# A change to a kernel

A Trainium2 kernel in raw Bass. Each change is traced through the code before it is run; then its result is given, and at the end why.

## The inputs

The reference program's inputs, by name, type and shape:

~~~text
L0_attn_x: float32 [4, 256, 256]
L0_attn_Wq: float32 [256, 256]
L0_attn_bq: float32 [256]
L0_attn_Wk: float32 [256, 256]
L0_attn_bk: float32 [256]
L0_attn_Wv: float32 [256, 256]
L0_attn_bv: float32 [256]
L0_attn_Wo: float32 [256, 256]
L0_attn_bo: float32 [256]
L0_ffn_router_weight: float32 [64, 256]
L0_ffn_gate_up_proj: float32 [64, 256, 192]
L0_ffn_down_proj: float32 [64, 96, 256]
L0_c: float32 [4, 256]
L0_wmod: float32 [256, 1536]
~~~

## The kernel

This version passes the check below. Parts that the changes do not touch are left out, as marked.

~~~python
import concourse.bass as bass
from concourse import mybir
from contextlib import ExitStack
def adaln_moe_program(nc, x, wqkvT, bias, woT, routerT, gate_up, down, cond, wmod,
                      rope, consts, token_ids, out):
    FP32, BF16, FP16 = mybir.dt.float32, mybir.dt.bfloat16, mybir.dt.float16
    I32, U32 = mybir.dt.int32, mybir.dt.uint32
    ACT, ALU, AX = mybir.ActivationFunctionType, mybir.AluOpType, mybir.AxisListType
    B, S, H = x.shape
    P = 128
    TPB = S // P
    HC = H // P
    NH = 16
    D = H // NH
    E, _, GU = gate_up.shape
    I = GU // 2
    K = 8
    CAP = 128
    TOK = B * S
    SLOTS = E * CAP
    ROW = H + 4
    NACC = 4
    ACCROWS = TOK + CAP
    EW = HC * (GU + 1) + H
    EARLY = 32
    GRP = 8
    SCALE = 1.0 / float(D) ** 0.5
    EPS = 1e-5
    FAR = -3.0e38
# ... lines 30 to 36 stand in the diff
            return ctx.enter_context(nc.sbuf_tensor(name, shape, dt))
        def sem(name):
            return ctx.enter_context(nc.semaphore(name))
        arena = sb("arena", [P, E * EW])
        x_sb = sb("x_sb", [P, B * TPB, H])
        gbB = sb("gbB", [P, B, H])
        rows = sb("rows", [P, TPB, ROW])
        cst = sb("cst", [P, 4 * P + NH + E])
        ident = cst[:, 0:P]
        tok = sb("tok", [P, B * TPB + 1], I32)
        router_sb = sb("router_sb", [P, HC, E])
        zero_row = sb("zero_row", [P, ROW])
        expert_w = arena[:, :].rearrange("p (e w) -> p e w", w=EW)
        NXE = 8
        stage = sb("stage", [P, NXE * (ROW + 5) + 2 * HC * CAP + 6 * I + 2 * CAP + NACC * H])
# ... lines 52 to 77 left out
        SC = TPB * S - P
        scratch = region(arena, EARLY * EW, E * EW)
        probT = scratch([2, 4 * SC])
        v_aug = scratch([TPB, NH, 32])
        qT = scratch([NH // 2, S], FP16)
        h1T = scratch([HC, S])
        xn = scratch([TPB, H])
        rope1 = scratch([TPB, 2 * H])
        rope2 = scratch([2 * H])
        q_split = scratch([TPB, NH, 4, D], FP16)
        k_split = scratch([TPB, NH, 4, D], FP16)
        att_sb = scratch([2, 512])
        att_tok = scratch([TPB, H])
# ... lines 91 to 101 stand in the diff
        before = region(arena, at, at + NH * S // 4)
        bias_p = before([3, P], BF16, parts=4 * H // P)
        at += NH * S // 4 + HC * S + TPB * H + (TPB + 1) * 2 * H + TPB * NH * 4 * D
        before = region(arena, at, at + 8 * H)
        bias_f = before([2, P], parts=4 * H // P)
        early = region(stage, 0, stage.shape[1])
        rope_sb = sb("rope_sb", [P, TPB, 2, D])
        kz = sb("kz", [P, NH, S], FP16)
# ... lines 110 to 116 left out
        onesb = sb("onesb", [P, P], BF16)[:, :]
        pickb = early([NH, P], BF16)
        ones3 = early([P], BF16, parts=3)
# ... lines 120 to 125 stand in the diff
        dump = h2T
        rs1 = sb("rs1", [P, 4, B * TPB])
        mv2 = sb("mv2", [P, TPB, 2])
        rs2 = sb("rs2", [P, 4, TPB])
        rmax = sb("rmax", [P, TPB, NH])
        negr = early([TPB, NH])
        neg2 = early([TPB, P // NH, NH], BF16)
        negT = early([S], BF16)
        rden = sb("rden", [P, TPB, NH])
        logit = early([TPB, E])
        logit_rep = early([TPB, E])
        top8 = sb("top8", [P, TPB, K])
        exp8 = sb("exp8", [P, TPB, K])
        sum8 = sb("sum8", [P, TPB])
# ... lines 140 to 144 left out
        bank = [ctx.enter_context(nc.psum_tensor(f"bank{i}", [P, 512], FP32)) for i in range(8)]
# ... lines 146 to 157 left out
        s_mb = sem("mod_broadcast")
# ... lines 159 to 172 left out
        a_mod = sem("mod_rows_copied")
# ... lines 174 to 193 left out
        p_s1 = sem("scores_for_max")
        v_max = sem("max_taken")
        v_neg = sem("neg_max_split")
        p_negT = sem("neg_max_T")
        a_negT = sem("neg_max_T_ready")
        p_s2 = sem("scoresT_in_bank")
        a_exp = sem("probs_ready")
        p_pv = sem("pv_done")
# ... lines 202 to 204 left out
        p_attT = sem("attT_in_bank")
        a_attT = sem("attT_ready")
# ... lines 207 to 213 stand in the diff
        v_top = sem("top8_ready")
        a_sum = sem("sum8_ready")
# ... lines 216 to 221 left out
        g_free = sem("rows_free")
# ... lines 223 to 246 left out
        ALL = range(TPB)
        chunks = [(g, 0, 4, 0) for g in range(4)] + [(g, i0, 2, 1) for g in range(4) for i0 in (0, 2)]
        def back_bank(what, alt):
# ... lines 250 to 255 stand in the diff
        block = ctx.enter_context(nc.Block())
        def linker(eng, chain):
            n = [0]
            def link(ins):
                n[0] += 1
                ins.then_inc(chain, 1)
                eng.wait_ge(chain, n[0])
# ... lines 263 to 267 left out
        def _(sp):
            wm = wmod.rearrange("(k p) n -> p k n", p=P)
            xr = x.rearrange("b (t p) h -> p (b t) h", p=P)
            sp.dma_start(x_sb[:, 0:TPB, :], xr[:, 0:TPB, :]).then_inc(s_x0, 16)
            sp.dma_start(condT[:, 0, :, :], cond).then_inc(s_ct, 16)
            sp.dma_start(wmod_sb[:, :, 0:2 * H], wm[:, :, 0:2 * H]).then_inc(s_m0, 16)
            sp.dma_start(bias_f[:, 0, :], bias).then_inc(s_bias, 16)
            sp.dma_start(cst[:, :], consts).then_inc(s_c, 16)
            sp.dma_start(wqkv_sb, wqkvT.rearrange("(k p) n -> p k n", p=P)).then_inc(s_w, 16)
            sp.dma_start(rope_sb[:, :, :, :], rope.rearrange("(t p) a d -> p t a d", p=P)).then_inc(s_rt, 16)
            sp.dma_start(tok[:, :], token_ids).then_inc(s_rt, 16)
            sp.dma_start(x_sb[:, TPB:, :], xr[:, TPB:, :]).then_inc(s_x, 16)
            sp.wait_ge(g_bias, 1)
# ... lines 281 to 283 left out
            sp.dma_start(wmod_sb[:, :, 2 * H:], wm[:, :, 2 * H:]).then_inc(s_m, 16)
            sp.dma_start(wo_sb, woT.rearrange("(k p) n -> p k n", p=P)).then_inc(s_w2, 16)
            sp.dma_start(router_sb[:, :, :], routerT.rearrange("(k p) n -> p k n", p=P)).then_inc(s_w2, 16)
            def load_experts(e0, n, s):
                some = bass.ds(e0, n)
                for k in range(HC):
                    sp.dma_start(expert_w[:, some, k * (GU + 1):k * (GU + 1) + GU],
                                 gate_up[some, k * P:(k + 1) * P, :].rearrange("e p f -> p e f")).then_inc(s, 16)
                sp.dma_start(expert_w[0:I, some, HC * (GU + 1):EW],
                             down[some, :, :].rearrange("e i h -> i e h")).then_inc(s, 16)
            sp.wait_ge(s_zero, 1)
            def fill_slots(n):
                sp.dma_start(slot_rows[n * 1024:(n + 1) * 1024, :].rearrange("(e c) r -> c e r", c=CAP),
                             zero_row[:, None, :].broadcast_to([P, 8, ROW])).then_inc(s_fill, 16)
            for n in range(2):
                fill_slots(n)
# ... lines 300 to 306 stand in the diff
            for a in range(NACC):
                sp.dma_start(sums[a].rearrange("(n p) h -> p n h", p=P),
                             zero_row[:, None, 0:H].broadcast_to([P, ACCROWS // P, H])).then_inc(s_fill, 16)
            for e0 in range(0, EARLY, GRP):
                load_experts(e0, GRP, s_ew)
            sp.wait_ge(v_slot, B * TPB)
            load_experts(EARLY, GRP, s_lw[0])
            sp.wait_ge(g_scat, 16 * K * B * TPB)
            def load_slots(i, j, first):
                e = GRP * i + j
                if not first:
                    sp.wait_ge(v_meta, e - GRP + 1)
                    sp.wait_ge(p_xeT, e - GRP + 1)
                sp.dma_start(xe[:, j, :], slot_rows.rearrange("(e c) r -> c e r", c=CAP)[:, e, :]).then_inc(xe_ld[j], 16)
# ... lines 321 to 332 left out
            for a in range(NACC):
                sp.wait_ge(added[a], 16 * adds_before(E, a))
# ... lines 335 to 338 left out
            for b in range(B):
                sp.wait_ge(v_out, b + 1)
                sp.dma_start(out[b].rearrange("(t p) h -> p t h", p=P), x_sb[:, bass.ts(b, TPB), :]).then_inc(s_out, 16)
            sp.wait_ge(s_out, 16 * B)
        @block.gpsimd
        def _(pool):
# ... lines 345 to 355 left out
            def fresh_rows(b):
                nc.gpsimd.memset(rows[:, :, H + 3:H + 4], 0.0)
                nc.gpsimd.tensor_copy(rows[:, :, H + 2:H + 3].bitcast(I32),
                                      tok[:, TPB * b:TPB * (b + 1)].rearrange("p (t o) -> p t o", o=1)).then_inc(g_free, 1)
# ... lines 360 to 367 left out
            nc.gpsimd.tensor_copy(identb, ident)
# ... lines 369 to 371 left out
            nc.gpsimd.tensor_copy(pickb[:, :, :], cst[:, 4 * P:4 * P + NH, None].broadcast_to([P, NH, P])).then_inc(g_csts, 1)
# ... lines 373 to 377 left out
                                          router_sb[:, k, e0:e1].rearrange("p (e o) -> p e o", o=1)).then_inc(g_rcol, 1)
            router_columns(0, EARLY)
# ... lines 380 to 399 stand in the diff
                if n == 1:
                    pool.wait_ge(p_s2, 12 * c + 7)
                elif n == 2:
                    pool.wait_ge(p_s2, 12 * c + 10)
                elif n == 3:
                    pool.wait_ge(p_s2, 12 * c + 12)
                elif n == 4:
                    pool.wait_ge(p_pv, 4 * c + 4)
                elif n == 5:
                    pool.wait_ge(p_attq, TPB * c + TPB)
                elif n == 6:
                    pool.wait_ge(p_s1, 12 * it + 2)
                elif n == 7:
                    pool.wait_ge(p_o, it)
                elif n == 8:
                    pool.wait_ge(p_s1, 12 * it + 5)
                elif n == 9:
                    pool.wait_ge(v_x2, it)
                elif n == 10:
                    pool.wait_ge(v_max, 12 * it + 4)
                elif n == 11:
                    pool.wait_ge(p_s1, 12 * it + 6)
                elif n == 12:
                    pool.wait_ge(v_max, 12 * it + 6)
                elif n == 13:
                    pool.wait_ge(p_log, it)
                elif n == 14:
                    pool.wait_ge(v_sel, it)
                elif n == 15:
                    pool.wait_ge(v_max, 12 * it + 10)
            def scatter(b):
# ... lines 431 to 436 stand in the diff
                    pool.wait_ge(g_sent, b + 1)
# ... lines 438 to 443 stand in the diff
                            beside(b, K * t + k)
                        elif b == B - 2:
                            beside_last_attention(K * t + k)
                        pool.indirect_dma_start(
                            slot_rows, bass.IndirectOffsetOnAxis(ap=idx[:, t, k:k + 1], axis=0),
                            src[:, t, :], None, bounds_check=SLOTS - 1, oob_is_err=False).then_inc(g_scat, 16)
# ... lines 450 to 455 left out
            def add_expert(e):
# ... lines 457 to 460 left out
                pool.indirect_dma_start(
                    sums[a], bass.IndirectOffsetOnAxis(ap=meta[:, j, 2:3].bitcast(U32), axis=0),
                    ye[:, j % NACC, :], None, bounds_check=ACCROWS - 1, oob_is_err=True,
                    compute_op=ALU.add).then_inc(added[a], 16)
# ... lines 465 to 467 left out
        def _(act):
            link, clear = linker(act, ach)
            act.wait_ge(s_ct, 16)
            nc.scalar.activation(condT[:, 1, :, :], condT[:, 0, :, :], ACT.Tanh, scale=0.5).then_inc(a_tanh, 1)
# ... lines 472 to 478 left out
            def front(it):
                act.wait_ge(p_xnT, it + 1)
                for k in range(HC):
                    nc.scalar.activation(h1T[:, k, :], bank[3][:, k * S:(k + 1) * S], ACT.Identity,
                                         bias=modT[:, k, bass.ts(it, 1)], scale=modT[:, 2 + k, bass.ts(it, 1)]).then_inc(a_h1T, 1)
            def high(it, t):
                act.wait_ge(v_rope, TPB * it + t + 1)
                nc.scalar.activation(q_split[:, t, :, 0:2, :], rope_part(t, 0), ACT.Copy).then_inc(a_hi, 1)
                nc.scalar.activation(k_split[:, t, :, 0::2, :], rope_part(t, 1), ACT.Copy).then_inc(a_hi, 1)
            def softmax(b, it):
                n = 0
                for g in range(4):
                    if g >= 2:
                        act.wait_ge(p_pv, 4 * b + g - 1)
                    for part in range(3):
                        act.wait_ge(p_s2, 12 * b + n + 1)
                        dst = probT[:, g % 2, part * 512:(part + 1) * 512]
                        nc.scalar.activation(dst, bank[4 + n % 3][:, :], ACT.Exp, scale=SCALE).then_inc(a_exp, 1)
# ... lines 497 to 499 left out
                    if g >= 2:
                        half = g - 2
                        act.wait_ge(p_pv, 4 * b + 2 * half + 2)
                        nc.scalar.activation(att_sb[:, half, :], bank[7][:, :], ACT.Copy).then_inc(a_att, 1)
            def v_copy(it):
                act.wait_ge(p_v, TPB * (it + 1))
                nc.scalar.activation(v_aug[:, :, :, 0:D], bank[3][:, :].rearrange("p (t h d) -> p t h d", t=TPB, h=NH),
                                     ACT.Copy).then_inc(a_vaug, 1)
            def k_copy(it, t):
                act.wait_ge(p_qkT, 4 * it + 2 * t + 2)
                src = bank16[(0, 3)[t]].rearrange("p (g q) -> p g q", q=P)
                for half in range(2):
                    r = slice(64 * half, 64 * half + 64)
                    nc.scalar.activation(kz[r, half::2, t * P:(t + 1) * P], src[r, :, :], ACT.Copy).then_inc(a_kT, 1)
            def att_copy(ts, n, alt):
                act.wait_ge(p_attT, n)
                q = slice(ts[0] * P, (ts[-1] + 1) * P)
                nc.scalar.activation(attT[:, :, q], back_bank("attT", alt)[:, :].rearrange("p (k q) -> p k q", k=HC)[:, :, q],
                                     ACT.Copy).then_inc(a_attT, 1)
# ... lines 519 to 529 stand in the diff
                    nc.scalar.activation(exp8[:, t, :], top8[:, t, :], ACT.Exp, bias=rows[:, t, H:H + 1],
                                         accum_out=sum8[:, t:t + 1]).then_inc(a_sum, 1)
            def negs(it):
                act.wait_ge(p_negT, it + 1)
                nc.scalar.activation(negT, bankb[0][:, 0:S], ACT.Copy).then_inc(a_negT, 1)
            def statistics(n0, n1):
                for n in range(n0, n1):
                    link(nc.scalar.activation(dump[:, n % TPB, :], x_sb[:, n, :], ACT.Identity, scale=1.0 / H,
                                              accum_out=mv1[:, n, 0:1]))
                link(nc.scalar.activation(neg_mean[:, n0:n1], mv1[:, n0:n1, 0], ACT.Copy, scale=-1.0 / float(H) ** 0.5))
                for n in range(n0, n1):
                    last = nc.scalar.activation(dump[:, n % TPB, :], x_sb[:, n, :], ACT.Square, scale=1.0 / float(H) ** 0.5,
                                                bias=neg_mean[:, n:n + 1], accum_out=mv1[:, n, 1:2])
# ... lines 543 to 553 left out
            v_copy(0)
            k_copy(0, 0)
            k_copy(0, 1)
# ... lines 557 to 563 stand in the diff
            def one_round(it, more):
                softmax(it - 1, it)
                v_copy(it)
                k_copy(it, 0)
                att_copy(ALL, it, 0)
                k_copy(it, 1)
# ... lines 570 to 576 stand in the diff
                clear()
                one_round(it, True)
            clear()
            one_round(B - 1, False)
            softmax(B - 1, None)
# ... lines 582 to 591 stand in the diff
                s = GRP * i + j
                if not last:
# ... lines 594 to 596 left out
                    nc.scalar.activation(xeT[:, j % 2, :], bank[j % 2][:, 0:HC * CAP], ACT.Copy).then_inc(a_xeT, 1)
                if not (first and j < 1) and not (last and j > 0):
# ... lines 599 to 603 left out
                    nc.scalar.activation(tanhg[:, q % 2, :], bank[2 + q % 2][:, 0:I], ACT.Tanh, scale=0.5).then_inc(a_tg, 1)
                    if not first:
                        act.wait_ge(v_ye, s - GRP + (j == 0))
                    nc.scalar.activation(gatew[:, q:q + 1], bank[2 + q % 2][:, GU:GU + 1], ACT.Exp,
                                         bias=meta[:, q, 0:1]).then_inc(a_w, 1)
                if not (first and j < 2) and not (last and j > 1):
# ... lines 610 to 613 left out
                    nc.scalar.activation(hidT[:, q % 2, :], bank[4 + q % 2][0:I, 0:CAP], ACT.Copy).then_inc(a_hidT, 1)
# ... lines 615 to 622 left out
        def _(pe):
            mm = nc.tensor.matmul
            def keep_warm(n, idle=bank[0]):
                for _ in range(n):
                    mm(idle[:, :], onesb, onesb[:, None, :].broadcast_to([P, 4, P]), start=True, stop=True)
# ... lines 628 to 631 left out
            for n in range(4):
                for k in range(HC):
                    last = mm(bank[4][:, n * B:(n + 1) * B], wmod_sb[:, k, n * P:(n + 1) * P], condT[:, 3, k, :],
# ... lines 635 to 637 left out
            def mod_columns(n0, n1):
                pe.wait_ge(s_m, 16)
                for n in range(n0, n1):
                    c = (n - 4 + HC) % (4 * HC)
                    for k in range(HC):
                        last = mm(bank[7][:, c * B:(c + 1) * B], wmod_sb[:, k, n * P:(n + 1) * P], condT[:, 3, k, :],
                                  start=k == 0, stop=k == HC - 1)
# ... lines 645 to 651 stand in the diff
                    pe.wait_ge(a_kT, 2 * TPB * it)
                pe.wait_ge(v_xn, it + 1)
                for t in range(TPB):
                    for k in range(HC):
                        last = nc.tensor.transpose(bank[3][:, k * S + t * P:k * S + (t + 1) * P],
                                                   xn[:, t, k * P:(k + 1) * P], ident)
                last.then_inc(p_xnT, 1)
            def qkv(it, t, what=(0, 1)):
                pe.wait_ge(a_h1T, HC * (it + 1))
                for n in what:
                    dst, c0, c1 = ((bank[1 + t][:, :], 0, 2 * H), (bank[3][:, t * H:(t + 1) * H], 2 * H, 3 * H))[n]
                    for k in range(HC):
                        mm(dst, h1T[:, k, t * P:(t + 1) * P], wqkv_sb[:, k, c0:c1], start=k == 0, stop=False)
                    if isinstance(it, int) and it == 0 and t == 0:
# ... lines 666 to 676 left out
            def scores_for_max(it, n0, n1, b):
                for n in range(n0, n1):
                    g, i0, nh, qt = chunks[n]
                    if n in (0, 4):
                        pe.wait_ge(v_qT, TPB * it + qt + 1)
                        pe.wait_ge(a_kT, 2 * (TPB * it + qt + 1))
                    heads = groups[g][i0:i0 + nh]
                    bk = bank[4 + n % 3]
                    if n >= 3:
                        pe.wait_ge(v_max, 12 * it + n - 2)
                    w = (qt + 1) * P
                    view = bk[:, 0:len(heads) * w].rearrange("p (h k) -> p h k", k=w)
                    mm(view[:, :, w - P:w], identb, maskb[:, None, :].broadcast_to([P, len(heads), P]),
                       start=True, stop=False, skip_group_check=True)
                    for i, h in enumerate(heads):
                        last = mm(view[:, i, :], qT[:, h // 2, qt * P:(qt + 1) * P], kz[:, h, 0:w],
                                  start=False, stop=i == len(heads) - 1, skip_group_check=True)
# ... lines 694 to 699 stand in the diff
                last.then_inc(p_negT, 1)
            def attend(b):
                pe.wait_ge(a_negT, b + 1)
                n = 0
                def pv(g):
# ... lines 705 to 709 left out
                    for kt in range(TPB):
                        for i, h in enumerate(groups[g]):
                            c = (g % 2) * S
                            src = (probT[:, g % 2, i * S:(i + 1) * S] if kt == 0 else
                                   probT[:, g % 2, 4 * S + i * P:4 * S + (i + 1) * P])
                            last = mm(bank[7][32 * i:32 * i + 32, c + kt * P:c + S], v_aug[:, kt, h, :], src,
                                      start=kt == 0, stop=kt == TPB - 1, skip_group_check=True)
                    last.then_inc(p_pv, 1)
                for g in range(4):
                    for heads, kt in ((groups[g][0:2], 0), (groups[g][2:4], 0), (groups[g], 1)):
# ... lines 720 to 731 left out
                        last.then_inc(p_s2, 1)
# ... lines 733 to 736 left out
            def att_transposes(b):
                pe.wait_ge(a_att, 2 * b + 2)
                for t in range(TPB):
                    for g in range(4):
                        last = nc.tensor.transpose(bank[4 + t][:, g * P:(g + 1) * P],
                                                   att_sb[:, g // 2, (g % 2) * S + t * P:(g % 2) * S + (t + 1) * P], ident)
                    last.then_inc(p_attq, 1)
            def out_transposes(b, ts, alt):
                for t in ts:
                    pe.wait_ge(v_att, TPB * b + t + 1)
                    for k in range(HC):
                        last = nc.tensor.transpose(back_bank("attT", alt)[:, k * S + t * P:k * S + (t + 1) * P],
                                                   att_tok[:, t, k * P:(k + 1) * P], ident)
                last.then_inc(p_attT, 1)
            def o_proj(ts, n, alt):
                pe.wait_ge(a_attT, n)
                for t in ts:
                    dst = back_bank("o", alt)[:, t * H:(t + 1) * H]
                    for k in range(HC):
# ... lines 756 to 770 stand in the diff
                                  router_sb[:, k, :], start=k == 0, stop=k == HC - 1)
                last.then_inc(p_log, 1)
            def ranks(ts, n, alt):
                pe.wait_ge(v_sel, n)
                for t in ts:
                    dst = back_bank("router", alt)[:, 256 + t * E:256 + (t + 1) * E]
                    mm(dst, prefixb, sel[:, t, :], start=True, stop=False)
                    last = mm(dst, onesb, seen[:, t, :], start=False, stop=True)
                last.then_inc(p_cum, 1)
            def one_round(it, more):
# ... lines 781 to 785 left out
                out_transposes(b, ALL, 0)
                scores_for_max(it, 0, 2, b)
                o_proj(ALL, it, 0)
# ... lines 789 to 815 stand in the diff
            qkv(0, 0, (0,))
            qkv(0, 1, (0,))
# ... lines 818 to 824 left out
            scores_for_max(0, 0, 3, None)
            front(1)
            scores_for_max(0, 3, 6, None)
            qkv(1, 0, (0,))
            scores_for_max(0, 6, 9, None)
            mod_transpose()
            qkv(1, 0, (1,))
            scores_for_max(0, 9, 12, None)
# ... lines 833 to 837 left out
            pe.wait_ge(a_mod, 1)
# ... lines 839 to 841 left out
            attend(B - 1)
            att_transposes(B - 1)
# ... lines 844 to 857 stand in the diff
                s = GRP * i + j
                if not last_:
# ... lines 860 to 862 left out
                    for k in range(HC):
                        last = nc.tensor.transpose(bank[j % 2][:, k * CAP:(k + 1) * CAP], xe[:, j, k * P:(k + 1) * P], ident)
# ... lines 865 to 875 left out
                if not (first and j < 2) and not (last_ and j > 1):
# ... lines 877 to 880 left out
                    nc.tensor.transpose(bank[4 + q % 2][0:I, 0:CAP], hid[:, q % 2, :], ident).then_inc(p_hidT, 1)
# ... lines 882 to 907 left out
        def _(dve):
# ... lines 909 to 913 left out
            V.tensor_scalar(condT[:, 3, :, :], condT[:, 2, :, :], 0.5, None, ALU.mult).then_inc(v_silu, 1)
            def statistics(n0, n1):
# ... lines 916 to 919 left out
                V.tensor_scalar(rs1[:, 0, n0:n1], mv1[:, n0:n1, 1], EPS, None, ALU.add).then_inc(v_var1, 1)
            def refine(rs):
                link(V.scalar_tensor_tensor(rs[:, 1, :], rs[:, 2, :], -0.5, rs[:, 2, :], ALU.mult, ALU.mult))
                link(V.tensor_tensor(rs[:, 1, :], rs[:, 1, :], rs[:, 0, :], ALU.mult))
                link(V.scalar_tensor_tensor(rs[:, 3, :], rs[:, 1, :], 1.5, rs[:, 2, :], ALU.add, ALU.mult))
# ... lines 925 to 927 left out
            refine(rs1[:, :, 0:TPB])
            def modulation_front():
                dve.wait_ge(p_modT, 1)
                modv = bank[4][:, 0:4 * B].rearrange("p (n b) -> p n b", b=B)
                link(V.tensor_copy(modT[:, 0:2, :], modv[:, 0:2, :]))
# ... lines 933 to 942 stand in the diff
                V.scalar_tensor_tensor(g, mod_t[:, 1, :, :], 0.25, mod_t[:, 0, :, :], ALU.max,
                                       ALU.mult).then_inc(v_mod, 1)
            def normalise(it):
                for t in range(TPB):
                    n = TPB * it + t
                    ins = V.tensor_scalar(xn[:, t, :], x_sb[:, n, :], mv1[:, n, 0:1], rs1[:, 3, bass.ts(n, 1)],
                                          ALU.subtract, ALU.mult)
# ... lines 950 to 953 left out
            def rope_tile(it, t):
                dve.wait_ge(p_qkv, TPB * it + t + 1)
                qk = bank[1 + t][:, :]
                pairs = qk.rearrange("p (m i two) -> p m i two", i=D // 2, two=2)
                r2 = rope2.rearrange("p (m i two) -> p m i two", i=D // 2, two=2)
# ... lines 959 to 966 left out
                V.tensor_tensor(rope1[:, t, :], rope1[:, t, :], rope2, ALU.add).then_inc(v_rope, 1)
                dve.wait_ge(v_rope, TPB * it + t + 1)
            def low(it, t):
                dve.wait_ge(a_hi, 2 * (TPB * it + t + 1))
                link(V.tensor_tensor(q_split[:, t, :, 2:4, :], rope_part(t, 0), q_split[:, t, :, 0:2, :], ALU.subtract))
                V.tensor_tensor(k_split[:, t, :, 1::2, :], rope_part(t, 1), k_split[:, t, :, 0::2, :],
                                ALU.subtract).then_inc(v_split, 1)
            def q_copy(it, t):
                dve.wait_ge(p_qkT, 4 * it + 2 * t + 1)
                src = bank16[(1, 2)[t]].rearrange("p (g q) -> p g q", q=P)
                V.tensor_copy(qT[:, :, t * P:(t + 1) * P], src).then_inc(v_qT, 1)
            def maxima(it, n0, n1):
                for n in range(n0, n1):
                    g, i0, nh, qt = chunks[n]
                    par, half = g // 2, g % 2
                    dve.wait_ge(p_s1, 12 * it + n + 1)
                    w = (qt + 1) * P
                    src = bank[4 + n % 3][:, 0:nh * w].rearrange("p (h k) -> p h k", k=w)
                    h0 = par + 8 * half + 2 * i0
                    V.tensor_reduce(rmax[:, qt, h0:h0 + 2 * nh - 1:2], src, AX.X, ALU.max).then_inc(v_max, 1)
            def split_maxima(it):
                dve.wait_ge(v_max, 12 * (it + 1))
                link(V.tensor_scalar(negr[:, :, :], rmax[:, :, :], -1.0, None, ALU.mult))
                link(V.tensor_copy(neg2[:, :, 0, :], negr[:, :, :]))
                V.tensor_tensor(neg2[:, :, 1, :], negr[:, :, :], neg2[:, :, 0, :], ALU.subtract).then_inc(v_neg, 1)
            def attention_out(b):
                for t in range(TPB):
                    dve.wait_ge(p_attq, TPB * b + t + 1)
                    src = bank[4 + t][:, :].rearrange("p (m c) -> p m c", c=32)
                    link(V.reciprocal(rden[:, t, :], src[:, :, D]))
                    dst = att_tok[:, t, :].rearrange("p (m par d) -> p par m d", par=2, d=D)
                    V.tensor_tensor(dst, src[:, :, 0:D].rearrange("p (par m) d -> p par m d", par=2),
                                    rden[:, t, :].rearrange("p (par m o) -> p par m o", par=2, o=1).broadcast_to([P, 2, NH // 2, D]),
                                    ALU.mult).then_inc(v_att, 1)
            def residual(b, ts, n, alt):
                dve.wait_ge(p_o, n)
                dve.wait_ge(s_mb, 32)
# ... lines 1004 to 1028 stand in the diff
                    link(V.max(top8[:, t, :], logit[:, t, :]))
                V.tensor_scalar(rows[:, a, H:H + 1], top8[:, a, 0:1], -1.0, None, ALU.mult).then_inc(v_top, 1)
                for t in ts:
                    link(V.match_replace(logit_rep[:, t, :], top8[:, t, :], logit[:, t, :], FAR))
                last = V.tensor_tensor(sel[:, a, :], logit[:, a, :], logit_rep[:, a, :], ALU.not_equal)
                for t in ts:
                    if t + 1 < TPB:
                        link(last)
                        last = V.tensor_tensor(seen[:, t + 1, :], seen[:, t, :], sel[:, t, :], ALU.add)
                last.then_inc(v_sel, 1)
                dve.wait_ge(v_sel, n)
            def slots(b, ts, n, alt):
                a = tiles(ts)
                dve.wait_ge(p_cum, n)
                rank = back_bank("router", alt)[:, 256:256 + TPB * E].rearrange("p (t e) -> p t e", t=TPB)[:, a, :]
                link(V.scalar_tensor_tensor(code[:, 0, a, :], rank, float(CAP), sel[:, a, :], ALU.is_le, ALU.mult))
                base = cst[:, None, 4 * P + NH:4 * P + NH + E].broadcast_to([P, len(ts), E])
                V.scalar_tensor_tensor(code[:, 1, a, :], rank, -1.0, base, ALU.mult, ALU.add).then_inc(v_rank, 1)
                dve.wait_ge(v_rank, n + 1)
                link(V.tensor_tensor(code[:, 0, a, :], code[:, 0, a, :], code[:, 1, a, :], ALU.mult))
                if len(ts) == TPB:
                    link(V.tensor_tensor(seen[:, 0, :], seen[:, TPB - 1, :], sel[:, TPB - 1, :], ALU.add))
                for t in ts:
                    link(V.max(code8[:, t, :], code[:, 0, t, :]))
                dve.wait_ge(a_sum, TPB * b + ts[-1] + 1)
                link(V.reciprocal(rows[:, a, H + 1], sum8[:, a]))
                for t in ts:
                    V.tensor_scalar(slot_idx[:, t, :], code8[:, t, :], -1.0, float(BIGSLOT), ALU.mult, ALU.add).then_inc(v_slot, 1)
# ... lines 1057 to 1060 left out
            def link(ins):
                chain_count[0] += 1
                plain_link(ins)
# ... lines 1064 to 1072 stand in the diff
            dve.wait_ge(v_rank, 1)
            link(V.memset(neg2[:, :, :, :], 0.0))
# ... lines 1075 to 1084 left out
            refine(rs1[:, :, TPB:2 * TPB])
# ... lines 1086 to 1090 left out
            V.tensor_scalar(rs1[:, 0, 2 * TPB:], mv1[:, 2 * TPB:, 1], EPS, None, ALU.add).then_inc(v_var1, 1)
            maxima(0, 4, 12)
            split_maxima(0)
            dve.wait_ge(a_rs1, 3)
            refine(rs1[:, :, 2 * TPB:])
            def one_round(it, more):
# ... lines 1097 to 1101 left out
                if more:
                    normalise(it + 1)
                q_copy(it, 0)
                attention_out(b)
# ... lines 1106 to 1118 stand in the diff
            clear()
            one_round(B - 1, False)
# ... lines 1121 to 1132 stand in the diff
                if not last_:
                    dve.wait_ge(xe_ld[j], 16 * i + 16)
# ... lines 1135 to 1137 left out
                if not (first and j < 1) and not (last_ and j > 0):
                    q = (j - 1) % GRP
                    gu = bank[2 + q % 2]
# ... lines 1141 to 1143 left out
                    link(V.scalar_tensor_tensor(hid0[:, q % 2, :], tanhg[:, q % 2, :], 1.0, gu[:, 0:I], ALU.add, ALU.mult))
                    V.scalar_tensor_tensor(hid[:, q % 2, :], hid0[:, q % 2, :], 0.5, gu[:, I:GU],
                                           ALU.mult, ALU.mult).then_inc(v_hid, 1)
                if not (first and j < 3):
# ... lines 1148 to 1152 left out
                    V.tensor_scalar(ye[:, q % NACC, :], bank[6 + q % 2][:, 0:H], gatew[:, q:q + 1], meta[:, q, 1:2],
                                    ALU.mult, ALU.mult).then_inc(v_ye, 1)
# ... lines 1155 to 1182 left out
def kernel(**inputs):
# ... lines 1184 to 1188 left out
    B, S, H = a["attn_x"].shape
    D, P, E, CAP = 16, 128, a["ffn_router_weight"].shape[0], 128
# ... lines 1191 to 1228 left out
~~~

## The check

Each version is built for the chip and then run in the instruction-level simulator with its race detector on. The run must end, and the outputs must be finite and agree with the reference within bounds. A version can fail by a data race, a semaphore race, a deadlock, NaN or inf, wrong values, a read of memory that it has not written, or a refusal by the build. The simulator fills memory that was never written with NaN and refuses most reads of bytes that still belong to an earlier tile.

## Change 1, to the kernel above

~~~diff
--- before.py
+++ after.py
@@ -30,7 +30,7 @@
     BIGSLOT = 2 * SLOTS
     slot_rows = nc.dram_tensor("slot_rows", [SLOTS, ROW], FP32, kind="Internal").ap()
     sums = [nc.dram_tensor(f"sum{a}", [ACCROWS, H], FP32, kind="Internal").ap() for a in range(NACC)]
-    mod_dram = nc.dram_tensor("mod_rows", [B, 4 * H], FP32, kind="Internal").ap()
+    mod_dram = nc.dram_tensor("mod_rows", [B, 2 * H], FP32, kind="Internal").ap()
     ctx = ExitStack()
     with ctx:
         def sb(name, shape, dt=FP32):
@@ -91,11 +91,11 @@
         attT = scratch([HC, S])
         wqkv_sb = scratch([HC, 3 * H])
         wo_sb = scratch([HC, H])
-        modB = scratch([B, 3 * H])
+        gaB = scratch([B, H])
         h2T = scratch([HC, S])
-        mod_cols = scratch([B, 4 * HC])
+        gates = scratch([B, 2 * HC])
         mod_t = scratch([2, B, 2 * HC])
-        mod_rows = scratch([P], parts=B * 4 * HC)
+        mod_rows = scratch([P], parts=B * 2 * HC)
         before = region(arena, EARLY * EW, EARLY * EW + 2 * 4 * SC)
         wmod_sb = before([HC, 6 * H])
         at = EARLY * EW + 2 * 4 * SC + TPB * NH * 32
@@ -120,6 +120,7 @@
         bias3 = early([4 * H], BF16, parts=3)
         condT = sb("condT", [P, 4, HC, B])
         modT = sb("modT", [P, 4, B])
+        modT2 = sb("modT2", [P, 4, B])
         stats = sb("stats", [P, B * TPB, 6])
         mv1 = sb("mv1", [P, B * TPB, 2])
         neg_mean = sb("neg_mean", [P, B * TPB])
@@ -207,7 +208,10 @@
         p_o = sem("o_proj_done")
         v_x2 = sem("x2_variance")
         a_rs2 = sem("rstd2_guess")
-        v_h2 = sem("h2_ready")
+        v_nm = sem("rstd2_and_mean_ready")
+        a_xn2 = sem("xn2_ready")
+        p_rows = sem("h2_rows_in_bank")
+        a_rows = sem("h2_rows_ready")
         p_h2T = sem("h2T_in_bank")
         a_h2T = sem("h2T_ready")
         p_log = sem("logits_in_bank")
@@ -250,6 +254,7 @@
             return bank[{"attT": (6, 3), "o": (7, 1), "h2T": (0, 2), "router": (7, 1)}[what][alt]]
         def tiles(ts):
             return slice(ts[0], ts[-1] + 1)
+        r2 = rope2.rearrange("p (t h) -> p t h", t=TPB)
         def rope_part(t, n):
             return (rope1[:, t, n * H:(n + 1) * H].rearrange("p (h o d) -> p h o d", h=NH, o=1)
                     .broadcast_to([P, NH, 2, D]))
@@ -300,7 +305,7 @@
             sp.wait_ge(a_mod, 1)
             sp.dma_start(mod_dram.rearrange("b (n p) -> (b n) p", p=P), mod_rows[:, :]).then_inc(s_md, 16)
             sp.wait_ge(s_md, 16)
-            sp.dma_start(modB, mod_dram[None, :, H:4 * H].broadcast_to([P, B, 3 * H])).then_inc(s_mb, 16)
+            sp.dma_start(gaB, mod_dram[None, :, H:2 * H].broadcast_to([P, B, H])).then_inc(s_mb, 16)
             sp.dma_start(gbB[:, :, :], mod_dram[None, :, 0:H].broadcast_to([P, B, H])).then_inc(s_mb, 16)
             for n in range(2, 8):
                 fill_slots(n)
@@ -380,20 +385,24 @@
             pool.wait_ge(s_fill, 16 * (8 + NACC))
             def beside_last_attention(n):
                 c = B - 1
-                if n in (1, 2, 3, 4):
-                    pool.wait_ge(p_s2, 12 * c + 3 + 2 * n)
-                elif n in (5, 6):
-                    pool.wait_ge(p_pv, 4 * c + n - 2)
-                elif n == 7:
+                if n == 1:
+                    pool.wait_ge(v_neg, B)
+                elif n in (2, 3, 4, 5, 6, 7):
+                    pool.wait_ge(p_s2, 12 * c + 2 * n - 3)
+                elif n in (8, 9):
+                    pool.wait_ge(p_pv, 4 * c + n - 5)
+                elif n == 10:
                     pool.wait_ge(p_attq, TPB * B)
-                elif n == 8:
+                elif n == 11:
                     pool.wait_ge(p_attT, B)
-                elif n == 9:
+                elif n == 12:
                     pool.wait_ge(p_o, B)
-                elif n == 10:
-                    pool.wait_ge(p_attT, B + 1)
-                elif n == 11:
+                elif n == 13:
                     pool.wait_ge(v_x2, B)
+                elif n == 14:
+                    pool.wait_ge(v_nm, B)
+                elif n == 15:
+                    pool.wait_ge(p_h2T, B)
             def beside(b, n):
                 c = b + 1
                 it = b + 2
@@ -431,6 +440,7 @@
                 src, idx = rows, slot_idx
                 pool.wait_ge(g_free, b + 1)
                 if b < B - 1:
+                    pool.wait_ge(a_rows, b + 1)
                     pool.wait_ge(v_slot, TPB * (b + 1))
                     nc.gpsimd.tensor_copy(sent_idx[:, :, :], slot_idx[:, :, :])
                     nc.gpsimd.tensor_copy(sent[:, :, :], rows[:, :, :]).then_inc(g_sent, 1)
@@ -438,6 +448,8 @@
                     fresh_rows(b + 1)
                     src, idx = sent, sent_idx
                 for t in range(TPB):
+                    if b == B - 1:
+                        pool.wait_ge(a_rows, B + t)
                     pool.wait_ge(v_slot, TPB * b + t + 1)
                     for k in range(K):
                         if b < B - 2:
@@ -519,11 +531,23 @@
             def rstd(ts, n):
                 act.wait_ge(v_x2, n)
                 rstd_guess(rs2[:, :, tiles(ts)]).then_inc(a_rs2, 1)
-            def h2_copy(ts, n, alt):
+            def h2_normalise(b, ts, n):
+                act.wait_ge(v_nm, n)
+                for t in ts:
+                    nc.scalar.activation(r2[:, t, :], x_sb[:, TPB * b + t, :], ACT.Identity, bias=rs2[:, 1, t:t + 1],
+                                         scale=rs2[:, 3, t:t + 1]).then_inc(a_xn2, 1)
+            def h2_copy(b, ts, n, alt):
                 act.wait_ge(p_h2T, n)
                 q = slice(ts[0] * P, (ts[-1] + 1) * P)
-                nc.scalar.activation(h2T[:, :, q], back_bank("h2T", alt)[:, :].rearrange("p (k q) -> p k q", k=HC)[:, :, q],
-                                     ACT.Copy).then_inc(a_h2T, 1)
+                for k in range(HC):
+                    src = back_bank("h2T", alt)[:, k * S:(k + 1) * S]
+                    nc.scalar.activation(h2T[:, k, q], src[:, q], ACT.Identity, bias=modT2[:, k, bass.ds(b, 1)],
+                                         scale=modT2[:, HC + k, bass.ds(b, 1)]).then_inc(a_h2T, 1)
+            def rows_copy(b, ts, n, alt):
+                act.wait_ge(p_rows, n)
+                act.wait_ge(g_free, b + 1)
+                src = back_bank("h2T", alt)[:, :].rearrange("p (t h) -> p t h", t=TPB)
+                nc.scalar.activation(rows[:, tiles(ts), 0:H], src[:, tiles(ts), :], ACT.Copy).then_inc(a_rows, 1)
             def exp_sums(ts, n):
                 act.wait_ge(v_top, n)
                 for t in ts:
@@ -557,7 +581,7 @@
             front(1)
             statistics(3 * TPB, B * TPB)
             act.wait_ge(p_modR, 1)
-            nc.scalar.activation(mod_rows[:, :], bank[7][0:B * 4 * HC, P:2 * P], ACT.Copy).then_inc(a_mod, 1)
+            nc.scalar.activation(mod_rows[:, :], bank[7][0:B * 2 * HC, P:2 * P], ACT.Copy).then_inc(a_mod, 1)
             negs(0)
             act.wait_ge(v_var1, 3)
             rstd_guess(rs1[:, :, 2 * TPB:]).then_inc(a_rs1, 1)
@@ -570,7 +594,9 @@
                 if more:
                     front(it + 1)
                 rstd(ALL, it)
-                h2_copy(ALL, it, 0)
+                h2_normalise(it - 1, ALL, it)
+                h2_copy(it - 1, ALL, it, 0)
+                rows_copy(it - 1, ALL, it, 0)
                 exp_sums(ALL, it)
                 negs(it)
             with act.Fori(1, B - 1) as it:
@@ -582,10 +608,14 @@
             for t in ALL:
                 att_copy((t,), B + t, t)
             rstd((0,), B)
-            h2_copy((0,), B, 0)
+            h2_normalise(B - 1, (0,), B)
+            h2_copy(B - 1, (0,), B, 0)
             rstd((1,), B + 1)
+            h2_normalise(B - 1, (1,), B + 1)
+            rows_copy(B - 1, (0,), B, 0)
             exp_sums((0,), B)
-            h2_copy((1,), B + 1, 1)
+            h2_copy(B - 1, (1,), B + 1, 1)
+            rows_copy(B - 1, (1,), B + 1, 1)
             exp_sums((1,), B + 1)
             nc.scalar.preload_act_table_set("exp_and_others")
             def expert_steps(i, j, first, last):
@@ -645,7 +675,7 @@
                 last.then_inc(p_mod, 1)
             def mod_transpose():
                 pe.wait_ge(v_mod, 1)
-                nc.tensor.transpose(bank[7][0:B * 4 * HC, P:2 * P], mod_cols.rearrange("p b n -> p (b n)"),
+                nc.tensor.transpose(bank[7][0:B * 2 * HC, P:2 * P], gates.rearrange("p b n -> p (b n)"),
                                     ident).then_inc(p_modR, 1)
             def front(it):
                 if not isinstance(it, int) or it > 0:
@@ -694,6 +724,8 @@
                     last.then_inc(p_s1, 1)
             def neg_transposes(it):
                 pe.wait_ge(v_neg, it + 1)
+                if not isinstance(it, int) or it > 0:
+                    pe.wait_ge(a_rows, it)
                 for t in range(TPB):
                     last = nc.tensor.transpose(bankb[0][:, t * P:(t + 1) * P],
                                                neg2[:, t, :, :].rearrange("p c h -> p (c h)"), identb)
@@ -756,15 +788,21 @@
                         mm(dst, attT[:, k, t * P:(t + 1) * P], wo_sb[:, k, :], start=k == 0, stop=False)
                     last = mm(dst, ones3, bias3[:, 3 * H:4 * H], start=False, stop=True)
                 last.then_inc(p_o, 1)
-            def h2_transposes(ts, n, alt):
-                pe.wait_ge(v_h2, n)
-                for t in ts:
+            def h2_transposes(b, ts, n, alt):
+                for t in ts:
+                    pe.wait_ge(a_xn2, TPB * b + t + 1)
                     for k in range(HC):
                         last = nc.tensor.transpose(back_bank("h2T", alt)[:, k * S + t * P:k * S + (t + 1) * P],
-                                                   rows[:, t, k * P:(k + 1) * P], ident)
+                                                   r2[:, t, k * P:(k + 1) * P], ident)
                 last.then_inc(p_h2T, 1)
+            def rows_transposes(ts, alt):
+                for t in ts:
+                    for k in range(HC):
+                        last = nc.tensor.transpose(back_bank("h2T", alt)[:, t * H + k * P:t * H + (k + 1) * P],
+                                                   h2T[:, k, t * P:(t + 1) * P], ident)
+                last.then_inc(p_rows, 1)
             def router(ts, n, alt):
-                pe.wait_ge(a_h2T, n)
+                pe.wait_ge(a_h2T, HC * n)
                 for t in ts:
                     for k in range(HC):
                         last = mm(back_bank("router", alt)[:, t * E:(t + 1) * E], h2T[:, k, t * P:(t + 1) * P],
@@ -789,27 +827,26 @@
                 scores_for_max(it, 2, 5, b)
                 if more:
                     front(it + 1)
-                    keep_warm(4)
                     qkv(it + 1, 0)
                 else:
-                    keep_warm(12)
+                    keep_warm(8)
                 scores_for_max(it, 5, 7, b)
-                keep_warm(2)
-                h2_transposes(ALL, it, 0)
-                scores_for_max(it, 7, 8, b)
+                h2_transposes(b, ALL, it, 0)
+                scores_for_max(it, 7, 9, b)
                 router(ALL, it, 0)
-                scores_for_max(it, 8, 11, b)
+                rows_transposes(ALL, 0)
+                scores_for_max(it, 9, 11, b)
                 if more:
                     qkv(it + 1, 1, (0,))
                 else:
-                    keep_warm(6)
+                    keep_warm(4, bank[3])
                 ranks(ALL, it, 0)
                 scores_for_max(it, 11, 12, b)
                 if more:
                     qkv(it + 1, 1, (1,))
-                keep_warm(4 if more else 8)
+                else:
+                    keep_warm(6, bank[3])
                 neg_transposes(it)
-                keep_warm(3, bank[4])
             front(0)
             keep_warm(2)
             pe.wait_ge(s_w, 16)
@@ -844,14 +881,19 @@
             for t in ALL:
                 out_transposes(B - 1, (t,), t)
                 o_proj((t,), B + t, t)
-            for t in ALL:
-                keep_warm(4)
-                h2_transposes((t,), B + t, t)
-                router((t,), B + t, t)
-                ranks((t,), B + t, t)
+            keep_warm(4, bank[4])
+            h2_transposes(B - 1, (0,), B, 0)
+            router((0,), B, 0)
+            rows_transposes((0,), 0)
+            keep_warm(2, bank[3])
+            h2_transposes(B - 1, (1,), B + 1, 1)
+            ranks((0,), B, 0)
+            router((1,), B + 1, 1)
+            rows_transposes((1,), 1)
+            ranks((1,), B + 1, 1)
             pe.wait_ge(v_slot, TPB * B)
             pe.wait_ge(g_scat, 16 * K * B * TPB)
-            keep_warm(7)
+            keep_warm(7, bank[4])
             pe.wait_ge(g_rcol, HC)
             pe.wait_ge(s_ew, 16 * 3 * EARLY // GRP)
             def expert_steps(i, j, first, last_):
@@ -933,10 +975,11 @@
                 V.tensor_scalar(modT[:, 2:4, :], modv[:, 2:4, :], 1.0, None, ALU.add).then_inc(v_modT, 1)
             def modulation_columns():
                 dve.wait_ge(p_mod, 2)
-                link(V.tensor_copy(mod_cols, bank[7][:, 0:B * 4 * HC].rearrange("p (n b) -> p b n", b=B)))
-                cb = mod_cols[:, :, 3 * HC:4 * HC]
-                link(V.tensor_scalar(cb, cb, 1.0, None, ALU.add))
-                g = mod_cols[:, :, 0:2 * HC]
+                cols = bank[7][:, 0:B * 4 * HC].rearrange("p (n b) -> p n b", b=B)
+                link(V.tensor_copy(modT2[:, 0:HC, :], cols[:, 2 * HC:3 * HC, :]))
+                link(V.tensor_scalar(modT2[:, HC:2 * HC, :], cols[:, 3 * HC:4 * HC, :], 1.0, None, ALU.add))
+                g = gates
+                link(V.tensor_copy(g, bank[7][:, 0:B * 2 * HC].rearrange("p (n b) -> p b n", b=B)))
                 link(V.tensor_scalar(mod_t[:, 0, :, :], g, 0.0, 2.0, ALU.is_ge, ALU.mult))
                 link(V.tensor_scalar(mod_t[:, 0, :, :], mod_t[:, 0, :, :], 1.0, None, ALU.subtract))
                 link(V.scalar_tensor_tensor(mod_t[:, 1, :, :], g, -1.0, g, ALU.mult, ALU.max))
@@ -1004,25 +1047,21 @@
                 for_all = tiles(ts)
                 xb = x_sb[:, bass.ds(TPB * b + ts[0], len(ts)), :]
                 link(V.tensor_tensor(r2[:, for_all, :], back_bank("o", alt)[:, :].rearrange("p (t h) -> p t h", t=TPB)[:, for_all, :],
-                                     mrow(b, 0, ts), ALU.mult))
+                                     mrow(b, ts), ALU.mult))
                 link(V.tensor_tensor(xb, xb, r2[:, for_all, :], ALU.add))
                 for t in ts:
                     link(V.bn_stats(stats[:, t, :], x_sb[:, TPB * b + t, :]))
                 for t in ts:
                     link(V.bn_aggr(mv2[:, t, :], stats[:, t, :]))
                 V.tensor_scalar(rs2[:, 0, for_all], mv2[:, for_all, 1], EPS, None, ALU.add).then_inc(v_x2, 1)
-            def hidden_rows(b, ts, n):
+            def finish_rstd(ts, n):
+                a = tiles(ts)
+                dve.wait_ge(a_rs2, n)
+                refine(rs2[:, :, a])
+                V.scalar_tensor_tensor(rs2[:, 1, a], mv2[:, a, 0], -1.0, rs2[:, 3, a], ALU.mult, ALU.mult).then_inc(v_nm, 1)
+            def picks(b, ts, n, alt):
                 a = tiles(ts)
                 dve.wait_ge(g_free, b + 1)
-                dve.wait_ge(a_rs2, n)
-                refine(rs2[:, :, a])
-                for t in ts:
-                    link(V.tensor_scalar(r2[:, t, :], x_sb[:, TPB * b + t, :], mv2[:, t, 0:1], rs2[:, 3, t:t + 1],
-                                         ALU.subtract, ALU.mult))
-                link(V.tensor_tensor(r2[:, a, :], r2[:, a, :], mrow(b, 2, ts), ALU.mult))
-                V.tensor_tensor(rows[:, a, 0:H], r2[:, a, :], mrow(b, 1, ts), ALU.add).then_inc(v_h2, 1)
-            def picks(ts, n, alt):
-                a = tiles(ts)
                 dve.wait_ge(p_log, n)
                 link(V.tensor_copy(logit[:, a, :], back_bank("router", alt)[:, 0:TPB * E].rearrange("p (t e) -> p t e", t=TPB)[:, a, :]))
                 for t in ts:
@@ -1064,9 +1103,8 @@
             def clear():
                 chain_count[0] = 0
                 plain_clear()
-            r2 = rope2.rearrange("p (t h) -> p t h", t=TPB)
-            def mrow(b, n, ts):
-                return modB[:, bass.ts(b, 1), n * H:(n + 1) * H].broadcast_to([P, len(ts), H])
+            def mrow(b, ts):
+                return gaB[:, bass.ts(b, 1), :].broadcast_to([P, len(ts), H])
             normalise(0)
             modulation_front()
             V.memset(seen[:, :, :], 0.0).then_inc(v_rank, 1)
@@ -1106,13 +1144,19 @@
                 q_copy(it, 1)
                 maxima(it, 0, 2)
                 residual(b, ALL, it, 0)
-                maxima(it, 2, 4)
-                hidden_rows(b, ALL, it)
-                maxima(it, 4, 8)
-                picks(ALL, it, 0)
-                maxima(it, 8, 12)
-                split_maxima(it)
-                slots(b, ALL, it, 0)
+                maxima(it, 2, 3)
+                finish_rstd(ALL, it)
+                maxima(it, 3, 9)
+                picks(b, ALL, it, 0)
+                if more:
+                    maxima(it, 9, 12)
+                    split_maxima(it)
+                    slots(b, ALL, it, 0)
+                else:
+                    maxima(it, 9, 10)
+                    slots(b, ALL, it, 0)
+                    maxima(it, 10, 12)
+                    split_maxima(it)
             with dve.Fori(1, B - 1) as it:
                 clear()
                 one_round(it, True)
@@ -1121,12 +1165,12 @@
             clear()
             attention_out(B - 1)
             residual(B - 1, (0,), B, 0)
-            hidden_rows(B - 1, (0,), B)
+            finish_rstd((0,), B)
             residual(B - 1, (1,), B + 1, 1)
-            picks((0,), B, 0)
+            finish_rstd((1,), B + 1)
+            picks(B - 1, (0,), B, 0)
             slots(B - 1, (0,), B, 0)
-            hidden_rows(B - 1, (1,), B + 1)
-            picks((1,), B + 1, 1)
+            picks(B - 1, (1,), B + 1, 1)
             slots(B - 1, (1,), B + 1, 1)
             def expert_steps(i, j, first, last_):
                 s = GRP * i + j
~~~

### Trace

1. Hunks in order.
- `mod_dram` shrinks to [B, 2H].
- `modB` becomes `gaB`, `mod_cols` becomes `gates`, and `mod_rows` has B·2·HC partitions.
- `modT2` [P, 4, B] is new.
- `v_h2` goes; `v_nm`, `a_xn2`, `p_rows`, `a_rows` come.
- `r2` moves up to the shared level.
- SP loads `gaB` instead of `modB`.
- Pool: new pacing in `beside_last_attention`; `a_rows` waits in `scatter`.
- ACT: `h2_normalise`, an affine `h2_copy`, and `rows_copy`.
- PE: `h2_transposes` reads `r2`; `rows_transposes` is new (bank 0 or 2); `neg_transposes` waits `a_rows`; `keep_warm` calls are moved.
- DVE: `modT2` and `gates` are filled; `finish_rstd` replaces `hidden_rows`; `maxima` and `slots` are reordered.

2. Modulation columns. H = 256, so HC = 2, with `c = (n - 4 + HC) % (4 * HC)`. n = 10, 11 give c = 0, 1; n = 4, 5 give 2, 3; n = 6, 7 give 4, 5; n = 8, 9 give 6, 7. The old `mrow` slices were gate at H:2H, shift (added) at 2H:3H and scale (multiplied) at 3H:4H. The new code copies columns 4:6 to `modT2[:, 0:HC]`, used as bias, and 6:8 plus 1.0 to `modT2[:, HC:2*HC]`, used as scale. `gates` takes columns 0:4, and `gaB` reads H:2H of the 2H-wide rows, which is the attention gate. The meanings agree.

3. Shapes. `gates` rearranged is [P, B·4], transposed to B·4 partitions of bank 7. `mod_rows` and the "(b n) p" view both have B·4 rows. The copy writes all of `gates` before the in-place ops read it. Shorter scratch pieces come after `wqkv_sb` and `wo_sb`, while the `before` overlays `wmod_sb`, `bias_p` and `bias_f` use offsets of earlier pieces, so those offsets do not move.

4. Is `modT2` ordered before ACT reads it? Both writes are wrapped in `link`, so DVE waits for each before the op that increments `v_mod`. PE waits `v_mod` and increments `p_modR`; ACT waits `act.wait_ge(p_modR, 1)` before round 1. Ordered.

5. `r2` aliases `rope2`. Round it, b = it-1: DVE `residual` writes and reads `r2` under links, then increments `v_x2`; `finish_rstd` later increments `v_nm`. ACT waits `v_nm` ≥ it before overwriting. PE reads after `a_xn2` ≥ 2b+1 and 2b+2. Could the next round's `rope_tile` or `residual` overwrite `r2` early? DVE `picks` waits `p_log`, raised by a matmul behind the h2 transposes. The Trainium skill (TensorE page) states that MATMULs complete in program order, so those reads are over.

6. `rs2` and operands. `refine` links its last write, then row 1 is rewritten as -mean·rstd and `v_nm` is raised. ACT computes x·rstd - mean·rstd from [P,1] scale and bias, the form that `front` uses. Next round's writes to `rs2` rows follow `p_log`, hence follow ACT's reads. In the tail, the two tiles use separate columns.

7. Bank 0 in a round. `h2_transposes` writes it; the earlier reader `k_copy(it, 0)` is covered by the `a_kT` wait in `scores_for_max`, and `negs(it-1)` by the `a_negT` wait in `attend`. ACT reads it in two activations, raising `a_h2T` twice. `router` waits `HC * n`, 2 at it = 1 and 2·it in a middle trip, so both reads are finished before `rows_transposes` rewrites bank 0. Then ACT `rows_copy` reads. Until then PE writes banks 4 to 6, 2, 3 and 7; `neg_transposes` waits `a_rows` ≥ it before touching bank 0. The default `keep_warm(8)` precedes the h2 transposes. No collision remains.

8. `keep_warm(4, bank[3])` in round B-1: is `k_copy(it, 1)` still reading bank 3? Chunk 4 waits `a_kT` ≥ 2·(2·it+2), raised after that copy, and `v_copy` comes earlier on ACT. Closed.

9. `rows`. ACT writes 0:H after `g_free` ≥ b+1, and DVE writes H and H+1 after the same wait, now in `picks`. Pool copies to `sent` after `a_rows` ≥ b+1 and `v_slot`, waits `g_sent`, then refreshes. For b = B-1 it waits `a_rows` ≥ B and B+1; the loop and round B-1 give B-1, the tail two more. The waits that left with `hidden_rows` (`g_free`, `a_rs2`) both reappear.

10. `h2T`. The next `h2_copy` follows ACT's own `p_rows` wait, so the transposes have finished reading. Late question: SP overwrites the arena after `v_slot` = B·TPB, while `rows_transposes((1,), 1)` now reads `h2T`. PE issues it before `ranks((1,), B + 1, 1)`; `slots` waits `p_cum` from that `ranks`, and matmuls complete in order. The read ends before the load.

11. Deadlock, round it. DVE does maxima 0 to 2, then waits `a_rs2`. PE chunk 5 needs `v_max` +3, present; chunk 6 needs +4, which follows `finish_rstd`. `front(it+1)` and `qkv` come before chunk 5, so ACT reaches `rstd`. Chunks 7 and 8 need +5 and +6, supplied by maxima up to chunk 5. DVE needs chunk 8 before `picks`, and PE issues chunk 8 before `router`. Chunks 9 and 10 need +7 and +8; `ranks` needs `v_sel` from `picks`; chunk 11 needs +9, supplied before `picks`. In round B-1 `slots` comes before maxima 10 and 11; its `p_cum` comes before chunk 11, and `a_sum` needs only `v_top` and `rows_copy`. No cycle.

12. Pool pacing. `v_neg` reaches B in round B-1. The `p_s2` targets are 12c+1 to 12c+11 for n = 2 to 7, and `p_pv` targets are 4c+3 and 4c+4. `p_attT`, `p_o`, `v_x2`, `v_nm` and `p_h2T` reach B on tail tile 0. ACT's need for `g_free` = B is met by `fresh_rows(B-1)`, issued before those paced scatters.

13. Tail order. PE: h2 tile 0, router 0, rows 0, h2 tile 1, ranks 0, router 1, rows 1, ranks 1. ACT: copy 0, rstd 1, normalise 1, rows 0, exp 0, copy 1, rows 1, exp 1. DVE finishes both rstd steps before `picks`. Each wait points to an earlier item. Tile 1 uses banks 2 and 1; bank 1's o_proj data is read before `v_x2`, hence before `a_xn2`. `keep_warm(4, bank[4])` follows `v_att` for both tiles, so bank 4's readers have finished. The last `keep_warm(7, bank[4])` follows `g_scat`.

14. Lines 1097 to 1101 and 705 to 709 are not printed; the argument needs only that the rope work heads the round, which the printed remainder of the round supports. Net three more semaphores and a tiny tensor do not suggest a build refusal. Rounding in the normalisation changes slightly, a small routing risk.

15. No fault is found. The riskiest new access is `rows_transposes((1,), 1)` reading `h2T` before the expert load reuses the arena, closed by `dve.wait_ge(p_cum, n)` in `slots`; next is bank 0, closed by `pe.wait_ge(a_rows, it)`. The forecast is a pass.

Verdict before the run: it passes the check (chance of passing: 88 in 100).

### Result

The version passed the check. It also gave the right result on a Trainium2 chip.

## Why change 1 passed

A near version failed with a data race:

~~~text
PsumBankConflict: PSUM bank conflict (core 0): Activation READ(bank0) and the earlier PE WRITE(bank0) both use PSUM bank 0, partitions 0-31, and nothing orders them: the earlier instruction is PE instruction #842 and engine Activation is only synchronized with PE instructions through #832.
Prior Instruction I-2466 :  PE Matmult out=[dt.float32@bank0_set:[[512, 128], [1, 512]]] in=[dt.bfloat16@onesb_set:[[128, 128], [0, 4], [1, 128]], dt.bfloat16@onesb_set:[[128, 128], [1, 128]]] start_tensor_calc=True stop_tensor_calc=True tile_size=(128, 128) tile_position=(0, 0) 
[cut]
~~~

From that version to this one:

~~~diff
--- before.py
+++ after.py
@@ -840,5 +840,5 @@
                     qkv(it + 1, 1, (0,))
                 else:
-                    keep_warm(4)
+                    keep_warm(4, bank[3])
                 ranks(ALL, it, 0)
                 scores_for_max(it, 11, 12, b)
@@ -846,5 +846,5 @@
                     qkv(it + 1, 1, (1,))
                 else:
-                    keep_warm(6)
+                    keep_warm(6, bank[3])
                 neg_transposes(it)
             front(0)
@@ -882,9 +882,9 @@
                 out_transposes(B - 1, (t,), t)
                 o_proj((t,), B + t, t)
-            keep_warm(4)
+            keep_warm(4, bank[4])
             h2_transposes(B - 1, (0,), B, 0)
             router((0,), B, 0)
             rows_transposes((0,), 0)
-            keep_warm(2)
+            keep_warm(2, bank[3])
             h2_transposes(B - 1, (1,), B + 1, 1)
             ranks((0,), B, 0)
@@ -894,5 +894,5 @@
             pe.wait_ge(v_slot, TPB * B)
             pe.wait_ge(g_scat, 16 * K * B * TPB)
-            keep_warm(7)
+            keep_warm(7, bank[4])
             pe.wait_ge(g_rcol, HC)
             pe.wait_ge(s_ew, 16 * 3 * EARLY // GRP)
~~~

The riskiest place is bank 0 in round B-1. `rows_transposes(ALL, 0)` leaves the transposed rows there and raises `p_rows`; ACT's `rows_copy` reads them only after `act.wait_ge(p_rows, n)`. Until `a_rows` rises, PE must not write bank 0. The line that keeps this is `keep_warm(4, bank[3])`, with `keep_warm(6, bank[3])` after it; `neg_transposes` is held by `pe.wait_ge(a_rows, it)`.

The near version had `keep_warm(4)`, whose default is `idle=bank[0]`. The message names a matmul of `onesb` broadcast into bank 0 against an Activation read, with Activation synchronized through #832. If #832 is the last rows transpose, chunks 9 and 10 add six matmuls and the warm-up four, giving #842, so the first call is likely. The old `keep_warm(6)`, and the tail's `keep_warm(2)` after `rows_transposes((0,), 0)`, had the same gap; neither was reported.

The rule comes from the message and the Trainium skill's PSUM page: two engines on one bank and quadrant must be ordered. These matmuls would also overwrite the rows.

Bank 3 is free: chunk 4's `a_kT` wait follows `k_copy(it, 1)`, and in the tail `o_proj` waits `a_attT`.

The trace in hindsight. The forecast was right. Step 7 decided it: it followed bank 0 from the transposes through `rows_copy` to the `a_rows` wait and counted the other PE writes as "banks 4 to 6, 2, 3 and 7". Step 8 closed bank 3 in round B-1. Step 13 never tested `keep_warm(2, bank[3])` in the tail, though `o_proj` waiting `a_attT` closes it. Step 14 leaned on left-out lines for the head of the round and on a guess about rounding; the result settles the check on both.

To carry over. When a change gives a PSUM bank a new reader on another engine, list every later write to that bank, including filler matmuls with a default bank argument, and find the wait that puts each after the read.
